# A change to a kernel

A Trainium2 kernel in raw Bass. Each change is traced through the code before it is run; then its result is given, and at the end why.

## The inputs

From the reference program:

~~~python
kernel_name = 'mk_seq_postln_d1_jaxref_r8_af30f6'
~~~

The reference program's inputs, by name, type and shape:

~~~text
L0_attn_x: float32 [2, 512, 256]
L0_attn_W_qkvz: float32 [256, 12288]
L0_attn_W_ba: float32 [256, 64]
L0_attn_conv_w: float32 [8192, 4]
L0_attn_dt_bias: float32 [32]
L0_attn_A_log: float32 [32]
L0_attn_norm_w: float32 [128]
L0_attn_W_out: float32 [4096, 256]
L0_ffn_Wr: float32 [256, 12]
L0_ffn_br: float32 [12]
L0_ffn_w1: float32 [12, 256, 640]
L0_ffn_b1: float32 [12, 640]
L0_ffn_w2: float32 [12, 640, 256]
L0_ffn_b2: float32 [12, 256]
L0_ffn_Wp1: float32 [256, 128]
L0_ffn_bp1: float32 [128]
L0_ffn_Wp2: float32 [128, 1]
L0_ffn_bp2: float32 [1]
~~~

## The kernel

This version passes the check below. Parts that the changes do not touch are left out, as marked.

~~~python
from contextlib import ExitStack
import concourse.bass as bass
from concourse import mybir
from concourse.alu_op_type import AluOpType as ALU
F32 = mybir.dt.float32
F16 = mybir.dt.float16
BF16 = mybir.dt.bfloat16
ACT = mybir.ActivationFunctionType
AX = mybir.AxisListType.X
P = 128
B, S, H = 2, 512, 256
NK, NV, D = 16, 32, 128
R = NV // NK
HT = H // P
M = B * S // P
CH = S // P
U = M * R
TAPS = 4
EPS = 1e-6
LN_EPS = 1e-5
LEVELS = 6
GATES = 6
BETA, NEG_GAMMA, GAMMA, KAPPA, TOTAL, LOGG = range(GATES)
E, TOPK, I = 12, 3, 640
IT = I // P
HP = H // 2
PARTS = [(0, 0), (0, 1), (1, 0)]
SCALE = 64.0
AHEAD = {"project": 2, "z": 1, "inverse": 1, "recur": 0}
def steps(stage, *items):
    return [(stage,) + item for item in items]
def convolve(t):
    return steps("project", ("proj", t), *(("tap", (t, j)) for j in range(1, TAPS)), ("silu", t))
def refine(half):
    return steps("inverse", *((s, g) for s in ("r0", "x1", "r1", "x2", "zT") for g in half))
def chain(stage, names, items):
    return steps(stage, *((name, x) for x in items for name in names))
GATE = chain("inverse", ["gate"], range(4))
INVERSE = chain("inverse", ["start"], range(2)) + [
    x for l in range(LEVELS) for s in ("y", "p", "turn") for x in chain("inverse", [s], [(l, 0), (l, 1)])]
RECUR = chain("recur", ["ks", "solve", "su"], range(CH))[1:]
WINDOWS = [
# ... lines 43 to 51 left out
    (steps("recur", ("power", 0)), 0.558, 0.575),
    (chain("inverse", ["aL"], range(4)), 0.204, 0.259),
    (convolve(0)[:1], 0.124, 0.156),
    (convolve(0)[1:], 0.232, 0.36),
    (convolve(1)[:1], 0.452, 0.484),
    (convolve(1)[1:], 0.484, 0.63),
    (refine((0, 1))[:4], 0.572, 0.646),
    (refine((0, 1))[4:], 0.646, 0.746),
    (refine((2, 3))[:4], 0.711, 0.783),
    (refine((2, 3))[4:], 0.784, 0.891),
    (chain("recur", ["weigh"], range(4)), 0.544, 0.744),
    (chain("recur", ["high"], range(4)), 0.582, 0.802),
    (chain("recur", ["tail"], range(4)), 0.624, 0.86),
    (chain("recur", ["output"], range(4)), 0.637, 0.963),
    (chain("z", ["z"], range(4)), 0.65, 0.885),
    (steps("project", ("tok", 0)), 0.556, 0.574),
# ... lines 68 to 77 left out
    (steps("recur", ("load", "out"), ("split", "out")), 0.135, 0.468),
# ... lines 79 to 83 left out
ORDER = ordered()
RINGS = {"fa": (0, 1), "fd": (2, 3, 4), "ba": (5, 6), "bd": (7,)}
def uses(ring, step, x):
# ... lines 87 to 96 left out
    if step == "start":
        return [("x0", x)] if ring == "fa" else []
    if step in ("y", "p"):
        return [(step,) + x] if ring == "fd" else []
    if step == "turn":
        return [("turn",) + x] if ring == "fa" else []
    if step in ("x1", "r1", "x2"):
        return [(step, x)] if ring == "fd" else []
    if step in ("r0", "zT"):
        return [(step, x)] if ring == "fa" else []
    if step in ("z", "solve"):
        return [(step, x)] if ring == "ba" else []
    if step == "ks":
        return [("ks", x)] if ring == "bd" else []
    if step == "su":
# ... lines 112 to 117 left out
def of_iteration(ring, n):
    return [(stage, use) for stage, step, x in ORDER if 0 <= n + AHEAD[stage] < NK for use in uses(ring, step, x)]
LISTS = {(ring, n): of_iteration(ring, n) for ring in RINGS for n in range(-2, NK)}
STARTS = {(ring, n): sum(len(LISTS[ring, i]) for i in range(-2, n)) for ring in RINGS for n in range(-2, NK)}
STAGE = {use: stage for ring in RINGS for stage, use in LISTS[ring, 1]}
def ordinal(ring, n, use):
    ahead = AHEAD[STAGE[use]]
    if isinstance(n, int):
        return STARTS[ring, n - ahead], LISTS[ring, n - ahead].index((STAGE[use], use))
    full = len(LISTS[ring, 1])
    return n * full + (STARTS[ring, 1] - (ahead + 1) * full), LISTS[ring, 1].index((STAGE[use], use))
def attention(nc, ins, y_tok, const, ones, bank):
    with ExitStack() as ctx:
        def sb(name, shape, dtype=F32):
            return ctx.enter_context(nc.sbuf_tensor(name, shape, dtype))
        def sem(name):
            return ctx.enter_context(nc.semaphore(name))
# ... lines 135 to 148 left out
        half = sb("half", [P, U])
        q_tok = sb("q_tok", [P, M, P])
        k_tok = sb("k_tok", [P, 2, M, P])
        v_tok = sb("v_tok", [P, 2, M, R, P])
        kT = sb("kT", [P, 2, M, P])
        qT = sb("qT", [P, M, P])
        work = sb("work", [P, 2, 4, P])
        qg, gl = work[:, 0], work[:, 1]
        IX = work
        qgT = sb("qgT", [P, 2, U, P])
        decay = sb("decay", [P, 2, 2, R, P])
        kkm = sb("kkm", [P, 2, 2, P])
        pT = sb("pT", [P, 2, U, P])
        aT = sb("aT", [P, U, P])
        aH = sb("aH", [P, U, P], F16)
        aL = sb("aL", [P, U, P], F16)
        ident16 = sb("ident16", [P, P], F16)
        minus16 = sb("minus16", [P, P], F16)
        X0 = sb("X0", [P, U, P], F16)
        Z0 = sb("Z0", [P, U, P], F16)
        Y = sb("Y", [P, 2, U // 2, P // 2], F16)
        res0 = Y[:].rearrange("p h u k -> p h (u k)").rearrange("p h (j d) -> p h j d", j=4)
        res1 = Y[:].bitcast(BF16).rearrange("p h u k -> p h (u k)").rearrange("p h (j d) -> p h j d", j=4)
        X1 = sb("X1", [P, 2, 4, P])
        Z = sb("Z", [P, U, P])
        zs = sb("zs", [P, U, P])
        kd = sb("kd", [P, 2, B, R, P])
        rh = sb("rh", [P, B, R, P])
        dl = sb("dl", [P, B, R, P])
        St = sb("St", [P, B, R, P])
# ... lines 179 to 190 left out
        ident, strict, upper, lower, first = (const[:, i] for i in range(5))
# ... lines 192 to 198 left out
        made, gate_step = sem("made"), sem("gate_step")
        fa_full, fa_evac, fd_full, fd_evac = map(sem, ("fa_full", "fa_evac", "fd_full", "fd_evac"))
        ba_full, ba_evac, bd_full, bd_evac = map(sem, ("ba_full", "ba_evac", "bd_full", "bd_evac"))
        gc_ready, tap_done, silu_done, sq_done = map(sem, ("gc_ready", "tap_done", "silu_done", "sq_done"))
        rs_ready, qg_ready, gl_ready, p_ready, z0_ready = map(sem, (
            "rs_ready", "qg_ready", "gl_ready", "p_ready", "z0_ready"))
        aL_ready, kd_ready, sq_out, sum_done, rso_ready, gated, kq_masked, aH_ready, ix_ready = map(sem, (
            "aL_ready", "kd_ready", "sq_out", "sum_done", "rso_ready", "gated", "kq_masked",
            "aH_ready", "ix_ready"))
        def fa(n, *use):
            before, k = ordinal("fa", n, use)
            return before + k
        def fd(n, *use):
            before, k = ordinal("fd", n, use)
            return before + k
        def ba(n, *use):
            before, k = ordinal("ba", n, use)
            return before + k
        def bd(n, *use):
            before, k = ordinal("bd", n, use)
            return before + k
        def place(ring, n, use):
            return bank[:, RINGS[ring][ordinal(ring, n, use)[1] % len(RINGS[ring])]]
        def fa_bank(n, *use):
            return place("fa", n, use)
        def fd_bank(n, *use):
            return place("fd", n, use)
        def ba_bank(n, *use):
            return place("ba", n, use)
        def bd_bank(n, *use):
            return place("bd", n, use)
        def half16(x):
            return x.bitcast(F16).rearrange("p (u t) -> p u t", u=8)
        def quads(x):
            return x.rearrange("p (a c) -> p a c", a=4)
        def run(eng, todo):
            def walk(n, par, known):
                for stage, step, arg in ORDER:
                    k = AHEAD[stage]
                    if (stage, step) in todo and (not known or 0 <= n + k < NK):
                        todo[stage, step](n + k, (par + k) % 2, arg)
            for n in (-2, -1, 0):
                walk(n, n % 2, True)
            with eng.Fori(0, (NK - 4) // 2) as i:
                walk(i * 2 + 1, 1, False)
                walk(i * 2 + 2, 0, False)
            for n in (NK - 3, NK - 2, NK - 1):
                walk(n, n % 2, True)
        with nc.Block() as block:
# ... lines 248 to 284 left out
            def _(pe):
# ... lines 286 to 293 left out
                def take_fa(n, *use):
                    return take("fa", fa_evac, n, use)
                def take_fd(n, *use):
                    return take("fd", fd_evac, n, use)
                def take_ba(n, *use):
                    return take("ba", ba_evac, n, use)
                def take_bd(n, *use):
                    return take("bd", bd_evac, n, use)
# ... lines 302 to 346 left out
                def turn_kq(n, par, _):
                    for name, rows, t in (("kT", k_tok[:, par], 1), ("qT", q_tok, 0)):
                        for h in range(2):
                            pe.wait_ge(fd_evac, fd(n, "tok", t, h) + 1)
                            out = take_fa(n, name, h)
                            for j in range(4):
                                last = turn(out[:, j * P:(j + 1) * P], rows[:, 4 * h + j], ident)
                            last.then_inc(fa_full, 1)
                def gate(n, par, g):
                    out = take_fa(n, "decay", g)
                    pe.wait_ge(gl_ready, 4 * n + g + 1)
                    for j in range(4):
                        last = mm(out[:, j * P:(j + 1) * P], gl[:, j], upper, start=True, stop=True)
                    last.then_inc(fa_full, 1)
                    out = take_fa(n, "qg", g)
                    pe.wait_ge(qg_ready, 4 * n + g + 1)
                    for j in range(4):
                        last = turn(out[:, j * P:(j + 1) * P], qg[:, j], ident)
                    last.then_inc(fa_full, 1)
                    out = take_fd(n, "kk", g)
                    pe.wait_ge(fa_evac, fa(n, "qT", g // 2) + 1)
                    for j in range(2):
                        m = 2 * g + j
                        mm(out[:, j * 2 * P:j * 2 * P + P], kT[:, par, m], kT[:, par, m], start=True, stop=True)
                        last = mm(out[:, j * 2 * P + P:(j + 1) * 2 * P], kT[:, par, m], qT[:, m],
                                  start=True, stop=True)
                    last.then_inc(fd_full, 1)
# ... lines 374 to 392 left out
                def p_level(n, par, lh):
                    l, h = lh
                    out = take_fd(n, "p", l, h)
                    pe.wait_ge(fd_evac, fd(n, "y", l, h) + 1)
                    if l:
                        pe.wait_ge(fa_evac, fa(n, "turn", l - 1, h) + 1)
                    for j in range(8):
                        last = mm(out[:, j * 64:(j + 1) * 64], Z0[:, 8 * h + j], Y[:, h, j], start=True, stop=True)
                    last.then_inc(fd_full, 1)
                def turn_level(n, par, lh):
                    l, h = lh
                    out = half16(take_fa(n, "turn", l, h))
                    pe.wait_ge(fd_evac, fd(n, "p", l, h) + 1)
                    for j in range(8):
                        last = turn(out[:, j], X0[:, 8 * h + j], ident16[:])
                    last.then_inc(fa_full, 1)
                def r0(n, par, g):
                    out = take_fa(n, "r0", g)
                    pe.wait_ge(aL_ready, 4 * n + g + 1)
                    for j in range(4):
                        u, at = 4 * g + j, slice(j * P, (j + 1) * P)
                        mm(out[:, at], aH[:, u], X0[:, u], start=True, stop=False)
                        mm(out[:, at], aL[:, u], X0[:, u], start=False, stop=False)
                        mm(out[:, at], ident16[:], X0[:, u], start=False, stop=False)
                        last = mm(out[:, at], minus16[:], ident16[:], start=False, stop=True)
                    last.then_inc(fa_full, 1)
                def step_x(n, g, name, res):
                    out = take_fd(n, name, g)
                    if name == "x1":
                        pe.wait_ge(fa_evac, fa(n, "r0", g) + 1)
                    else:
                        pe.wait_ge(fd_evac, fd(n, "r1", g) + 1)
                    for j in range(4):
                        last = mm(out[:, j * P:(j + 1) * P], Z0[:, 4 * g + j], res[:, g % 2, j], start=True, stop=True)
                    last.then_inc(fd_full, 1)
                def x1(n, par, g):
                    step_x(n, g, "x1", res0)
                def r1(n, par, g):
                    out = take_fd(n, "r1", g)
                    pe.wait_ge(fd_evac, fd(n, "x1", g) + 1)
                    for j in range(4):
                        last = mm(out[:, j * P:(j + 1) * P], aT[:, 4 * g + j], X1[:, g % 2, j], start=True, stop=True)
                    last.then_inc(fd_full, 1)
                def x2(n, par, g):
                    step_x(n, g, "x2", res1)
                def turn_z(n, par, g):
                    out = take_fa(n, "zT", g)
                    pe.wait_ge(fd_evac, fd(n, "x2", g) + 1)
                    for j in range(4):
                        last = turn(out[:, j * P:(j + 1) * P], X1[:, g % 2, j], ident)
                    last.then_inc(fa_full, 1)
                def z(n, par, i):
                    if i == 0:
                        pe.wait_ge(z_low, n + 1)
                    out = take_ba(n, "z", i)
                    for j in range(2):
                        m = 2 * i + j
                        for a in range(HT):
                            for k, (x, w) in enumerate(PARTS):
                                last = mm(out[:, j * 256:(j + 1) * 256], x16[:, x, a, m * P:(m + 1) * P], z16[:, w, a, :],
                                          start=(a == k == 0), stop=(a == HT - 1 and k == len(PARTS) - 1))
                    last.then_inc(ba_full, 1)
                def seqs(c):
                    return [(b, r, (b * CH + c) * R + r, slice((b * R + r) * P, (b * R + r + 1) * P))
                            for b in range(B) for r in range(R)]
                def ks(n, par, c):
                    out = take_bd(n, "ks", c)
                    for b in range(B):
                        last = mm(out[:, b * 2 * P:(b + 1) * 2 * P], kT[:, par, b * CH + c],
                                  St[:, b].rearrange("p r d -> p (r d)"), start=True, stop=True)
                    last.then_inc(bd_full, 1)
                    out = take_ba(n, "out", c)
                    for b, r, u, at in seqs(c):
                        mm(out[:, at], qgT[:, par, u], St[:, b, r], start=(b == r == 0), stop=False,
                           skip_group_check=True)
                def solve(n, par, c):
                    out = take_ba(n, "solve", c)
                    if c:
                        pe.wait_ge(bd_evac, bd(n, "ks", c) + 1)
                    else:
                        pe.wait_ge(fa_evac, fa(n, "zT", 3) + 1)
                    for b, r, u, at in seqs(c):
                        last = mm(out[:, at], Z[:, u], rh[:, b, r] if c else v_tok[:, par, b * CH + c, r],
                                  start=True, stop=True)
                    last.then_inc(ba_full, 1)
                def su(n, par, c):
                    if c < CH - 1:
                        out = take_bd(n, "su", c)
                        pe.wait_ge(kd_ready, (CH - 1) * n + c + 1)
                    pe.wait_ge(ba_evac, ba(n, "solve", c) + 1)
                    if c < CH - 1:
                        for b, r, u, at in seqs(c):
# ... lines 485 to 491 left out
                def tail(n, par, g):
# ... lines 493 to 497 left out
                    last.then_inc(ba_full, 1)
                def output(n, par, g):
                    if g == 0:
                        pe.wait_ge(out_low, n + 1)
# ... lines 502 to 506 left out
                                last = mm(out[:, j * H:(j + 1) * H], oT[:, g % 2, o, 2 * j + r], out16[:, w, r, :],
                                          start=(r == i == 0), stop=(r == R - 1 and i == len(PARTS) - 1))
                    last.then_inc(bd_full, 1)
                run(pe, {("project", "proj"): proj, ("project", "tok"): tok, ("project", "v"): turn_v,
                         ("project", "kq"): turn_kq, ("inverse", "gate"): gate, ("inverse", "start"): start,
                         ("inverse", "y"): y_level, ("inverse", "p"): p_level, ("inverse", "turn"): turn_level,
                         ("inverse", "r0"): r0, ("inverse", "x1"): x1, ("inverse", "r1"): r1,
                         ("inverse", "x2"): x2, ("inverse", "zT"): turn_z, ("z", "z"): z,
                         ("recur", "ks"): ks, ("recur", "solve"): solve, ("recur", "su"): su,
                         ("recur", "tail"): tail, ("recur", "output"): output})
            @block.scalar
            def _(act):
                do = nc.scalar.activation
                ba_v = con[:, 0, 0:512].rearrange("p (m n k) -> p m n k", m=M, n=NK)
                gsc = con[:, 1].rearrange("p (i m n r) -> p i m n r", i=4, m=M, n=NK)
                act.wait_ge(x_in, 48)
                do(x16[:, 0], xT, ACT.Copy).then_inc(x16_high, 1)
                act.wait_ge(x16_low, 2)
                act.wait_ge(made, 2)
                act.wait_ge(gate_step, 2)
                do(gsc[:, 0], ba_v[:, :, :, 0:R], ACT.Exp, scale=-1.0).then_inc(gate_step, 1)
                act.wait_ge(gate_step, 5)
                do(gsc[:, 2], gsc[:, 2], ACT.Exp, scale=-1.0).then_inc(gate_step, 1)
                act.wait_ge(gate_step, 6)
                do(gsc[:, 2], gsc[:, 2], ACT.Ln, bias=1.0).then_inc(gate_step, 1)
# ... lines 532 to 556 left out
                def split(n, par, which):
# ... lines 558 to 567 left out
                    else:
                        act.wait_ge(wo_in, 16 * n + 16)
                        if not isinstance(n, int) or n:
                            act.wait_ge(bd_full, bd(n - 1, "op", 3) + 1)
                        do(out16[:, 0], w_out, ACT.Copy, scale=normw[:, 0:1]).then_inc(out_high, 1)
                def silu(n, par, t):
                    act.wait_ge(tap_done, 12 * n + 3 * t + 3)
# ... lines 575 to 578 left out
                            .then_inc(sq_done, 1)
                def evac_v(n, par, rh):
                    r, h = rh
                    act.wait_ge(fa_full, fa(n, "v", r, h) + 1)
                    do(v_tok[:, par, 4 * h:4 * h + 4, r], quads(fa_bank(n, "v", r, h)), ACT.Copy).then_inc(fa_evac, 1)
                def turn_kq(n, par, _):
                    if not isinstance(n, int) or n:
                        act.wait_ge(fd_evac, fd(n - 1, "r1", 3) + 1)
                    for name, dst in (("kT", kT[:, par]), ("qT", qT)):
                        for h in range(2):
                            act.wait_ge(fa_full, fa(n, name, h) + 1)
                            do(dst[:, 4 * h:4 * h + 4], quads(fa_bank(n, name, h)), ACT.Copy).then_inc(fa_evac, 1)
                    act.wait_ge(gc_ready, n + 1)
                    act.wait_ge(fd_evac, fd(n, "tok", 0, 1) + 1)
                    decayed_queries(n, par, 0)
                def decayed_queries(n, par, g):
# ... lines 595 to 598 left out
                def gate(n, par, g):
                    act.wait_ge(fa_full, fa(n, "decay", g) + 1)
                    if not isinstance(n, int) or n or g >= 2:
                        act.wait_ge(p_ready, 4 * n + g - 1)
                    do(decay[:, g % 2].rearrange("p m r t -> p (m r t)"), fa_bank(n, "decay", g), ACT.Exp)\
                        .then_inc(fa_evac, 1)
                    act.wait_ge(fa_full, fa(n, "qg", g) + 1)
                    do(qgT[:, par, 4 * g:4 * g + 4], quads(fa_bank(n, "qg", g)), ACT.Copy).then_inc(fa_evac, 1)
                    if g < 3:
                        decayed_queries(n, par, g + 1)
                    if g:
                        high_part(n, g - 1)
                def high_part(n, g):
                    act.wait_ge(fd_evac, fd(n, "kk", g) + 1)
                    do(aH[:, 4 * g:4 * g + 4], aT[:, 4 * g:4 * g + 4], ACT.Copy).then_inc(aH_ready, 1)
                def start(n, par, h):
                    act.wait_ge(fa_full, fa(n, "x0", h) + 1)
                    do(X0[:, 8 * h:8 * h + 8], half16(fa_bank(n, "x0", h)), ACT.Copy).then_inc(fa_evac, 1)
                    if h == 0:
                        high_part(n, 3)
                def turn_level(n, par, lh):
                    l, h = lh
                    b = 2 ** (l + 1)
                    act.wait_ge(fa_full, fa(n, "turn", l, h) + 1)
                    src = fa_bank(n, "turn", l, h).bitcast(F16).rearrange("p (q w b) -> p q w b", w=2, b=b)[:, :, 1]
                    dst = Z0[:, 8 * h:8 * h + 8].rearrange("p u t -> p (u t)")\
                        .rearrange("p (q w b) -> p q w b", w=2, b=b)[:, :, 1]
                    do(dst, src, ACT.Copy).then_inc(fa_evac, 1)
                def r0(n, par, g):
                    act.wait_ge(fa_full, fa(n, "r0", g) + 1)
                    do(res0[:, g % 2], quads(fa_bank(n, "r0", g)), ACT.Copy, scale=-1.0).then_inc(fa_evac, 1)
                def turn_z(n, par, g):
                    act.wait_ge(fa_full, fa(n, "zT", g) + 1)
                    if not isinstance(n, int) or n:
                        act.wait_ge(ba_full, ba(n - 1, "solve", CH - 1) + 1)
                    do(Z[:, 4 * g:4 * g + 4], quads(fa_bank(n, "zT", g)), ACT.Copy).then_inc(fa_evac, 1)
                def z(n, par, i):
                    act.wait_ge(ba_full, ba(n, "z", i) + 1)
                    if not isinstance(n, int) or n:
                        act.wait_ge(ba_full, ba(n - 1, "oT", i) + 1)
                    do(zs[:, 4 * i:4 * i + 4], quads(ba_bank(n, "z", i)), ACT.Silu, scale=1.0 / SCALE).then_inc(ba_evac, 1)
                def solve(n, par, c):
                    act.wait_ge(ba_full, ba(n, "solve", c) + 1)
                    for b in range(B):
                        for r in range(R):
# ... lines 644 to 646 left out
                    last.then_inc(ba_evac, 1)
                def su(n, par, c):
                    act.wait_ge(ba_full, ba(n, "out", c) + 1)
                    src = ba_bank(n, "out", c).rearrange("p (b r d) -> p b r d", b=B, r=R)
                    if not isinstance(n, int) or n or c >= 2:
                        act.wait_ge(sum_done, 5 * n + c - 1)
                    do(sqo[:, c % 2], src, ACT.Square).then_inc(sq_out, 1)
                    dst = oo[:].rearrange("p (b c r) d -> p b c r d", b=B, c=CH)[:, :, c]
                    do(dst, src, ACT.Copy).then_inc(ba_evac, 1)
                def weigh(n, par, g):
                    act.wait_ge(gated, 4 * n + g + 1)
                    do(oo16[:, g, 0], oo[:, 4 * g:4 * g + 4], ACT.Copy).then_inc(oo_high, 1)
                def tail(n, par, g):
                    act.wait_ge(ba_full, ba(n, "oT", g) + 1)
                    do(oT[:, g % 2].rearrange("p k u d -> p (k u) d"), half16(ba_bank(n, "oT", g)), ACT.Copy)\
                        .then_inc(ba_evac, 1)
                run(act, {("project", "proj"): proj, ("project", "silu"): silu, ("project", "v"): evac_v,
                          ("project", "kq"): turn_kq, ("inverse", "gate"): gate, ("inverse", "start"): start,
                          ("inverse", "turn"): turn_level, ("inverse", "r0"): r0, ("inverse", "zT"): turn_z, ("z", "z"): z,
                          ("recur", "solve"): solve, ("recur", "su"): su, ("recur", "high"): weigh, ("recur", "tail"): tail,
                          ("project", "split"): split, ("z", "split"): split, ("recur", "split"): split})
            @block.vector
            def _(dve):
                tt, ts, stt = nc.vector.tensor_tensor, nc.vector.tensor_scalar, nc.vector.scalar_tensor_tensor
                nc.vector.memset(ones[:], 1.0).then_inc(made, 1)
# ... lines 672 to 675 left out
                dve.wait_ge(x16_high, 1)
                tt(x16[:, 1], xT, x16[:, 0], ALU.subtract).then_inc(x16_low, 1)
                dve.wait_ge(gate_in, 48)
                ts(normw[:], normw[:], SCALE, None, ALU.mult).then_inc(x16_low, 1)
# ... lines 680 to 751 left out
                def gate(n, par, g):
                    dve.wait_ge(fd_full, fd(n, "kk", g) + 1)
                    dve.wait_ge(fa_evac, fa(n, "decay", g) + 1)
                    kk = fd_bank(n, "kk", g).rearrange("p (m k t) -> p m k t", m=2, k=2)
                    if not isinstance(n, int) or n or g:
                        dve.wait_ge(p_ready, 4 * n + g)
                    tt(kkm[:], kk, const[:, 1:3].unsqueeze(1).broadcast_to([P, 2, 2, P]), ALU.mult)\
                        .then_inc(kq_masked, 1)
                    dve.wait_ge(kq_masked, 4 * n + g + 1)
                    for j in range(4):
                        u = 4 * g + j
                        last = stt(out=aT[:, u], in0=kkm[:, j // 2, 0], scalar=gc[:, par, BETA, u // 2, u % 2:u % 2 + 1],
                                   in1=decay[:, g % 2, j // 2, j % 2], op0=ALU.mult, op1=ALU.mult)
                    last.then_inc(fd_evac, 1)
                    Zg = Z0[:, 4 * g:4 * g + 4]
                    dve.wait_ge(fd_evac, fd(n, "kk", g) + 1)
                    tt(Zg, aT[:, 4 * g:4 * g + 4], first.unsqueeze(1).broadcast_to([P, 4, P]), ALU.mult)\
                        .then_inc(z0_ready, 1)
                    dve.wait_ge(z0_ready, 8 * n + 2 * g + 1)
                    tt(Zg, Zg, ident16[:].unsqueeze(1).broadcast_to([P, 4, P]), ALU.add).then_inc(z0_ready, 1)
                def y_level(n, par, lh):
                    l, h = lh
                    dve.wait_ge(fd_full, fd(n, "y", l, h) + 1)
                    tt(Y[:, h], fd_bank(n, "y", l, h).rearrange("p (u k) -> p u k", u=8),
                       ymask[:, l].unsqueeze(1).broadcast_to([P, 8, P // 2]), ALU.mult).then_inc(fd_evac, 1)
                def p_level(n, par, lh):
                    l, h = lh
                    b = 2 ** (l + 1)
                    dve.wait_ge(fd_full, fd(n, "p", l, h) + 1)
                    x = X0[:, 8 * h:8 * h + 8].rearrange("p u t -> p (u t)")\
                        .rearrange("p (q w b) -> p q w b", w=2, b=b)[:, :, 0]
                    tt(x, x, fd_bank(n, "p", l, h).rearrange("p (q b) -> p q b", b=b), ALU.subtract)\
                        .then_inc(fd_evac, 1)
                def x1(n, par, g):
                    dve.wait_ge(fd_full, fd(n, "x1", g) + 1)
                    if not isinstance(n, int) or n or g >= 2:
                        dve.wait_ge(fa_full, fa(n, "zT", g - 2) + 1 if g >= 2 else fa(n - 1, "zT", g + 2) + 1)
                    tt(X1[:, g % 2], X0[:, 4 * g:4 * g + 4], quads(fd_bank(n, "x1", g)), ALU.add).then_inc(fd_evac, 1)
                def r1(n, par, g):
                    dve.wait_ge(fd_full, fd(n, "r1", g) + 1)
                    dve.wait_ge(ix_ready, 4 * n + g + 1)
                    tt(res1[:, g % 2], IX[:, g % 2], quads(fd_bank(n, "r1", g)), ALU.subtract).then_inc(fd_evac, 1)
                def x2(n, par, g):
                    dve.wait_ge(fd_full, fd(n, "x2", g) + 1)
                    tt(X1[:, g % 2], X1[:, g % 2], quads(fd_bank(n, "x2", g)), ALU.add).then_inc(fd_evac, 1)
                def ks(n, par, c):
                    dve.wait_ge(bd_full, bd(n, "ks", c) + 1)
                    for b in range(B):
                        for r in range(R):
                            m = b * CH + c
                            at = slice((b * R + r) * P, (b * R + r + 1) * P)
                            last = stt(out=rh[:, b, r], in0=bd_bank(n, "ks", c)[:, at],
                                       scalar=gc[:, par, NEG_GAMMA, m, r:r + 1], in1=v_tok[:, par, m, r],
                                       op0=ALU.mult, op1=ALU.add)
                    last.then_inc(bd_evac, 1)
                def su(n, par, c):
                    if c < CH - 1:
                        dve.wait_ge(bd_full, bd(n, "su", c) + 1)
                        if c == 0:
                            nc.vector.tensor_copy(St[:].rearrange("p b r d -> p (b r d)"), bd_bank(n, "su", c))\
# ... lines 812 to 831 left out
                def weigh(n, par, g):
                    if g == 0:
                        dve.wait_ge(rso_ready, n + 2)
                        dve.wait_ge(ba_evac, ba(n, "out", CH - 1) + 1)
                    for j in range(4):
                        u = 4 * g + j
                        last = stt(out=oo[:, u], in0=oo[:, u], scalar=rso[:, u:u + 1], in1=zs[:, u],
                                   op0=ALU.mult, op1=ALU.mult)
                    last.then_inc(gated, 1)
                def output(n, par, g):
                    dve.wait_ge(bd_full, bd(n, "op", g) + 1)
                    dst = acc[:, 2 * g:2 * g + 2].rearrange("p m h -> p (m h)")
                    stt(out=dst, in0=bd_bank(n, "op", g), scalar=1.0 / SCALE, in1=dst, op0=ALU.mult, op1=ALU.add)\
                        .then_inc(bd_evac, 1)
                run(dve, {("project", "split"): split, ("z", "split"): split, ("recur", "split"): split,
                          ("project", "tap"): tap, ("project", "tok"): tok, ("inverse", "gate"): gate,
                          ("inverse", "y"): y_level, ("inverse", "p"): p_level,
                          ("inverse", "x1"): x1, ("inverse", "r1"): r1, ("inverse", "x2"): x2,
                          ("recur", "ks"): ks, ("recur", "su"): su, ("recur", "weigh"): weigh, ("recur", "output"): output})
            @block.gpsimd
            def _(pool):
                tt = nc.gpsimd.tensor_tensor
                nc.gpsimd.memset(half[:], -0.5).then_inc(rso_ready, 1)
                pool.wait_ge(rso_ready, 1)
                pool.wait_ge(gate_in, 48)
                pool.wait_ge(const_in, 32)
                def tok(n, par, t):
                    pool.wait_ge(fd_evac, fd(n, "norm", t) + 1)
                    tt(rs[:, t], ss[:, t], half[:, 0:M], ALU.pow).then_inc(rs_ready, 1)
                def decay_operand(n, par, g):
                    if not isinstance(n, int) or n or g:
                        pool.wait_ge(fa_full, fa(n, "decay", g - 1) + 1 if g else fa(n - 1, "decay", 3) + 1)
                    tt(gl.rearrange("p (m r) d -> p m r d", m=2),
                       lower.unsqueeze(1).unsqueeze(1).broadcast_to([P, 2, R, P]),
                       gc[:, par, LOGG, 2 * g:2 * g + 2].unsqueeze(3).broadcast_to([P, 2, R, P]), ALU.mult)\
                        .then_inc(gl_ready, 1)
                def turn_kq(n, par, _):
                    pool.wait_ge(gc_ready, n + 1)
                    if not isinstance(n, int) or n:
                        pool.wait_ge(fd_evac, fd(n - 1, "r1", 3) + 1)
                    decay_operand(n, par, 0)
                def gate(n, par, g):
                    if g < 3:
                        decay_operand(n, par, g + 1)
                    pool.wait_ge(fa_evac, fa(n, "decay", g) + 1)
                    pool.wait_ge(kq_masked, 4 * n + g + 1)
                    tt(pT[:, par, 4 * g:4 * g + 4].rearrange("p (m r) d -> p m r d", m=2),
                       kkm[:, :, 1].unsqueeze(2).broadcast_to([P, 2, R, P]), decay[:, g % 2], ALU.mult).then_inc(p_ready, 1)
                def low_part(n, par, g):
                    pool.wait_ge(aH_ready, 4 * n + g + 1)
                    tt(aL[:, 4 * g:4 * g + 4], aT[:, 4 * g:4 * g + 4], aH[:, 4 * g:4 * g + 4], ALU.subtract)\
                        .then_inc(aL_ready, 1)
                def x1(n, par, g):
                    pool.wait_ge(fd_evac, fd(n, "x1", g) + 1)
                    tt(IX[:, g % 2], ident.unsqueeze(1).broadcast_to([P, 4, P]), X1[:, g % 2], ALU.subtract)\
                        .then_inc(ix_ready, 1)
                def decayed_keys(n, par, c):
                    if c < CH - 1:
                        if not isinstance(n, int) or n or c >= 2:
                            pool.wait_ge(bd_full, bd(n, "su", c - 2) + 1 if c >= 2 else bd(n - 1, "su", 2 - c) + 1)
                        tt(kd[:, c % 2],
                           k_tok[:, par].rearrange("p (b c) d -> p b c d", b=B)[:, :, c].unsqueeze(2)
                           .broadcast_to([P, B, R, P]),
                           gc[:, par, KAPPA].rearrange("p (b c) r -> p b c r", b=B)[:, :, c].unsqueeze(3)
                           .broadcast_to([P, B, R, P]), ALU.mult).then_inc(kd_ready, 1)
                def z(n, par, i):
                    if i == 3:
                        pool.wait_ge(gc_ready, n + 1)
                        decayed_keys(n, par, 0)
                        decayed_keys(n, par, 1)
                def solve(n, par, c):
                    if c == 2:
                        decayed_keys(n, par, 2)
                def low_outputs(n, par, g):
                    pool.wait_ge(oo_high, 4 * n + g + 1)
                    tt(oo16[:, g, 1], oo[:, 4 * g:4 * g + 4], oo16[:, g, 0], ALU.subtract).then_inc(oo_low, 1)
                def power(n, par, _):
                    pool.wait_ge(sum_done, 5 * n + 5)
                    tt(rso[:], sso[:], half[:], ALU.pow).then_inc(rso_ready, 1)
                run(pool, {("project", "tok"): tok, ("project", "kq"): turn_kq, ("inverse", "gate"): gate,
                           ("inverse", "aL"): low_part, ("inverse", "x1"): x1, ("z", "z"): z, ("recur", "solve"): solve,
                           ("recur", "power"): power, ("recur", "high"): low_outputs})
H32 = 5
FFN_H = [(t, h) for t in range(IT) for h in range(2)]
FFN_O = list(range(M // 2))
def feed_forward(nc, ins, y, const, ones, bank, out_dram):
    with ExitStack() as ctx:
        def sb(name, shape, dtype=F32):
            return ctx.enter_context(nc.sbuf_tensor(name, shape, dtype))
        def sem(name):
            return ctx.enter_context(nc.semaphore(name))
# ... lines 923 to 947 left out
        before = sb("before", [P, E, E])
        rank = sb("rank", [P, M, E])
        weigh = sb("weigh", [P, 2, M, E])
# ... lines 951 to 960 left out
        ident = const[:, 0]
# ... lines 962 to 969 left out
        HK, OK = len(FFN_H), len(FFN_O)
        def h_bank(k):
            return bank[:, k % 2]
        def o_bank(k):
            return bank[:, 2 + k % 2]
# ... lines 975 to 987 left out
        def pow_chunks(pool, base):
            pool.wait_ge(norm_step, base + M + 2)
            nc.gpsimd.tensor_tensor(rstd[:], rstd[:], power[:], ALU.pow).then_inc(norm_step, 1)
# ... lines 991 to 1183 left out
                def split1(n, par):
                    split(n, w1_high, w1_low, w1_16, w1, par)
                def split2(n, par):
                    split(n, w2_high, w2_low, w2_16, w2, par)
                split1(0, 0)
                split1(1, 1)
                def per_expert(x):
                    return x.unsqueeze(2).broadcast_to([P, M, E])
# ... lines 1192 to 1286 left out
            def _(pool):
                nc.gpsimd.memset(power[:], -0.5).then_inc(power_made, 1)
                pool.wait_ge(power_made, 1)
                pow_chunks(pool, 0)
                tt = nc.gpsimd.tensor_tensor
                for g in range(4):
                    pool.wait_ge(y16_high, g + 1)
                    at = slice(2 * g * P, (2 * g + 2) * P)
                    tt(y16[:, 1, :, at], yT[:, :, at], y16[:, 0, :, at], ALU.subtract).then_inc(y16_low, 1)
                def first(n, par):
                    for k, (t, h) in enumerate(FFN_H):
                        pool.wait_ge(h_evac, n * HK + k + 1)
                        at = slice(h * S, (h + 1) * S)
                        tt(h16[:, par, 1, t, at], h32[:, k % H32], h16[:, par, 0, t, at], ALU.subtract)\
                            .then_inc(h_low, 1)
                with pool.Fori(0, E // 2) as i:
                    first(i * 2, 0)
                    first(i * 2 + 1, 1)
                pow_chunks(pool, M + 3)
def program(nc, ins, out):
    with ExitStack() as ctx:
        y = ctx.enter_context(nc.sbuf_tensor("y", [P, M, H], F32))
        const = ctx.enter_context(nc.sbuf_tensor("const_sb", [P, 5, P], F32))
        ones = ctx.enter_context(nc.sbuf_tensor("ones", [P, P], F32))
        bank = ctx.enter_context(nc.psum_tensor("bank", [P, 8, 512], F32))
        attention(nc, ins, y, const, ones, bank)
        feed_forward(nc, ins, y, const, ones, bank, out)
# ... lines 1314 to 1324 left out
def kernel(**inputs):
# ... lines 1326 to 1328 left out
    def attn(name):
        return np.ascontiguousarray(inputs["L0_attn_" + name])
    def ffn(name):
        return np.ascontiguousarray(inputs["L0_ffn_" + name])
# ... lines 1333 to 1346 left out
    ins = {k: nc.dram_tensor("in_" + k, a.shape, F32, kind="ExternalInput").ap() for k, a in arrays.items()}
    out = nc.dram_tensor("out_dram", (B, S, H), F32, kind="ExternalOutput").ap()
# ... lines 1349 to 1352 left out
~~~

## The check

Each version is built for the chip and then run in the instruction-level simulator with its race detector on. The run must end, and the outputs must be finite and agree with the reference within bounds. A version can fail by a data race, a semaphore race, a deadlock, NaN or inf, wrong values, a read of memory that it has not written, or a refusal by the build. The simulator fills memory that was never written with NaN and refuses most reads of bytes that still belong to an earlier tile.

## Change 1, to the kernel above

~~~diff
--- before.py
+++ after.py
@@ -32,7 +32,7 @@
 def convolve(t):
     return steps("project", ("proj", t), *(("tap", (t, j)) for j in range(1, TAPS)), ("silu", t))
 def refine(half):
-    return steps("inverse", *((s, g) for s in ("r0", "x1", "r1", "x2", "zT") for g in half))
+    return steps("inverse", *((s, g) for s in ("res", "once", "Z") for g in half))
 def chain(stage, names, items):
     return steps(stage, *((name, x) for x in items for name in names))
 GATE = chain("inverse", ["gate"], range(4))
@@ -55,10 +55,10 @@
     (convolve(0)[1:], 0.232, 0.36),
     (convolve(1)[:1], 0.452, 0.484),
     (convolve(1)[1:], 0.484, 0.63),
-    (refine((0, 1))[:4], 0.572, 0.646),
-    (refine((0, 1))[4:], 0.646, 0.746),
-    (refine((2, 3))[:4], 0.711, 0.783),
-    (refine((2, 3))[4:], 0.784, 0.891),
+    (refine((0, 1))[:2], 0.572, 0.646),
+    (refine((0, 1))[2:], 0.646, 0.746),
+    (refine((2, 3))[:2], 0.711, 0.783),
+    (refine((2, 3))[2:], 0.784, 0.891),
     (chain("recur", ["weigh"], range(4)), 0.544, 0.744),
     (chain("recur", ["high"], range(4)), 0.582, 0.802),
     (chain("recur", ["tail"], range(4)), 0.624, 0.86),
@@ -100,9 +100,9 @@
         return [(step,) + x] if ring == "fd" else []
     if step == "turn":
         return [("turn",) + x] if ring == "fa" else []
-    if step in ("x1", "r1", "x2"):
+    if step == "res":
         return [(step, x)] if ring == "fd" else []
-    if step in ("r0", "zT"):
+    if step in ("once", "Z"):
         return [(step, x)] if ring == "fa" else []
     if step in ("z", "solve"):
         return [(step, x)] if ring == "ba" else []
@@ -154,7 +154,6 @@
         qT = sb("qT", [P, M, P])
         work = sb("work", [P, 2, 4, P])
         qg, gl = work[:, 0], work[:, 1]
-        IX = work
         qgT = sb("qgT", [P, 2, U, P])
         decay = sb("decay", [P, 2, 2, R, P])
         kkm = sb("kkm", [P, 2, 2, P])
@@ -168,8 +167,8 @@
         Z0 = sb("Z0", [P, U, P], F16)
         Y = sb("Y", [P, 2, U // 2, P // 2], F16)
         res0 = Y[:].rearrange("p h u k -> p h (u k)").rearrange("p h (j d) -> p h j d", j=4)
-        res1 = Y[:].bitcast(BF16).rearrange("p h u k -> p h (u k)").rearrange("p h (j d) -> p h j d", j=4)
-        X1 = sb("X1", [P, 2, 4, P])
+        res1 = sb("res1", [P, 2, 4, P], BF16)
+        once = sb("once", [P, 2, 4, P], F16)
         Z = sb("Z", [P, U, P])
         zs = sb("zs", [P, U, P])
         kd = sb("kd", [P, 2, B, R, P])
@@ -202,9 +201,9 @@
         gc_ready, tap_done, silu_done, sq_done = map(sem, ("gc_ready", "tap_done", "silu_done", "sq_done"))
         rs_ready, qg_ready, gl_ready, p_ready, z0_ready = map(sem, (
             "rs_ready", "qg_ready", "gl_ready", "p_ready", "z0_ready"))
-        aL_ready, kd_ready, sq_out, sum_done, rso_ready, gated, kq_masked, aH_ready, ix_ready = map(sem, (
+        aL_ready, kd_ready, sq_out, sum_done, rso_ready, gated, kq_masked, aH_ready, res_high = map(sem, (
             "aL_ready", "kd_ready", "sq_out", "sum_done", "rso_ready", "gated", "kq_masked",
-            "aH_ready", "ix_ready"))
+            "aH_ready", "res_high"))
         def fa(n, *use):
             before, k = ordinal("fa", n, use)
             return before + k
@@ -406,40 +405,33 @@
                     for j in range(8):
                         last = turn(out[:, j], X0[:, 8 * h + j], ident16[:])
                     last.then_inc(fa_full, 1)
-                def r0(n, par, g):
-                    out = take_fa(n, "r0", g)
+                def residual(n, par, g):
+                    out = take_fd(n, "res", g)
                     pe.wait_ge(aL_ready, 4 * n + g + 1)
+                    pe.wait_ge(fa_evac, fa(n, "turn", LEVELS - 1, g // 2) + 1)
                     for j in range(4):
                         u, at = 4 * g + j, slice(j * P, (j + 1) * P)
                         mm(out[:, at], aH[:, u], X0[:, u], start=True, stop=False)
                         mm(out[:, at], aL[:, u], X0[:, u], start=False, stop=False)
                         mm(out[:, at], ident16[:], X0[:, u], start=False, stop=False)
                         last = mm(out[:, at], minus16[:], ident16[:], start=False, stop=True)
+                    last.then_inc(fd_full, 1)
+                def apply_once(n, par, g):
+                    out = take_fa(n, "once", g)
+                    pe.wait_ge(res_high, 4 * n + g + 1)
+                    for j in range(4):
+                        last = mm(out[:, j * P:(j + 1) * P], res0[:, g % 2, j], Z0[:, 4 * g + j], start=True, stop=True)
                     last.then_inc(fa_full, 1)
-                def step_x(n, g, name, res):
-                    out = take_fd(n, name, g)
-                    if name == "x1":
-                        pe.wait_ge(fa_evac, fa(n, "r0", g) + 1)
-                    else:
-                        pe.wait_ge(fd_evac, fd(n, "r1", g) + 1)
+                def finish_z(n, par, g):
+                    out = take_fa(n, "Z", g)
+                    pe.wait_ge(fd_evac, fd(n, "res", g) + 1)
+                    pe.wait_ge(fa_evac, fa(n, "once", g) + 1)
                     for j in range(4):
-                        last = mm(out[:, j * P:(j + 1) * P], Z0[:, 4 * g + j], res[:, g % 2, j], start=True, stop=True)
-                    last.then_inc(fd_full, 1)
-                def x1(n, par, g):
-                    step_x(n, g, "x1", res0)
-                def r1(n, par, g):
-                    out = take_fd(n, "r1", g)
-                    pe.wait_ge(fd_evac, fd(n, "x1", g) + 1)
-                    for j in range(4):
-                        last = mm(out[:, j * P:(j + 1) * P], aT[:, 4 * g + j], X1[:, g % 2, j], start=True, stop=True)
-                    last.then_inc(fd_full, 1)
-                def x2(n, par, g):
-                    step_x(n, g, "x2", res1)
-                def turn_z(n, par, g):
-                    out = take_fa(n, "zT", g)
-                    pe.wait_ge(fd_evac, fd(n, "x2", g) + 1)
-                    for j in range(4):
-                        last = turn(out[:, j * P:(j + 1) * P], X1[:, g % 2, j], ident)
+                        u, at = 4 * g + j, slice(j * P, (j + 1) * P)
+                        mm(out[:, at], res0[:, g % 2, j], once[:, g % 2, j], start=True, stop=False)
+                        mm(out[:, at], res1[:, g % 2, j], Z0[:, u], start=False, stop=False)
+                        mm(out[:, at], res0[:, g % 2, j], Z0[:, u], start=False, stop=False)
+                        last = mm(out[:, at], ident16[:], Z0[:, u], start=False, stop=True)
                     last.then_inc(fa_full, 1)
                 def z(n, par, i):
                     if i == 0:
@@ -470,7 +462,7 @@
                     if c:
                         pe.wait_ge(bd_evac, bd(n, "ks", c) + 1)
                     else:
-                        pe.wait_ge(fa_evac, fa(n, "zT", 3) + 1)
+                        pe.wait_ge(fa_evac, fa(n, "Z", 3) + 1)
                     for b, r, u, at in seqs(c):
                         last = mm(out[:, at], Z[:, u], rh[:, b, r] if c else v_tok[:, par, b * CH + c, r],
                                   start=True, stop=True)
@@ -510,8 +502,8 @@
                 run(pe, {("project", "proj"): proj, ("project", "tok"): tok, ("project", "v"): turn_v,
                          ("project", "kq"): turn_kq, ("inverse", "gate"): gate, ("inverse", "start"): start,
                          ("inverse", "y"): y_level, ("inverse", "p"): p_level, ("inverse", "turn"): turn_level,
-                         ("inverse", "r0"): r0, ("inverse", "x1"): x1, ("inverse", "r1"): r1,
-                         ("inverse", "x2"): x2, ("inverse", "zT"): turn_z, ("z", "z"): z,
+                         ("inverse", "res"): residual, ("inverse", "once"): apply_once, ("inverse", "Z"): finish_z,
+                         ("z", "z"): z,
                          ("recur", "ks"): ks, ("recur", "solve"): solve, ("recur", "su"): su,
                          ("recur", "tail"): tail, ("recur", "output"): output})
             @block.scalar
@@ -582,8 +574,6 @@
                     act.wait_ge(fa_full, fa(n, "v", r, h) + 1)
                     do(v_tok[:, par, 4 * h:4 * h + 4, r], quads(fa_bank(n, "v", r, h)), ACT.Copy).then_inc(fa_evac, 1)
                 def turn_kq(n, par, _):
-                    if not isinstance(n, int) or n:
-                        act.wait_ge(fd_evac, fd(n - 1, "r1", 3) + 1)
                     for name, dst in (("kT", kT[:, par]), ("qT", qT)):
                         for h in range(2):
                             act.wait_ge(fa_full, fa(n, name, h) + 1)
@@ -624,14 +614,21 @@
                     dst = Z0[:, 8 * h:8 * h + 8].rearrange("p u t -> p (u t)")\
                         .rearrange("p (q w b) -> p q w b", w=2, b=b)[:, :, 1]
                     do(dst, src, ACT.Copy).then_inc(fa_evac, 1)
-                def r0(n, par, g):
-                    act.wait_ge(fa_full, fa(n, "r0", g) + 1)
-                    do(res0[:, g % 2], quads(fa_bank(n, "r0", g)), ACT.Copy, scale=-1.0).then_inc(fa_evac, 1)
-                def turn_z(n, par, g):
-                    act.wait_ge(fa_full, fa(n, "zT", g) + 1)
+                def residual(n, par, g):
+                    act.wait_ge(fd_full, fd(n, "res", g) + 1)
+                    if g >= 2:
+                        act.wait_ge(fa_full, fa(n, "Z", g - 2) + 1)
+                    do(res0[:, g % 2], quads(fd_bank(n, "res", g)), ACT.Copy, scale=-1.0).then_inc(res_high, 1)
+                def apply_once(n, par, g):
+                    act.wait_ge(fa_full, fa(n, "once", g) + 1)
+                    if g >= 2:
+                        act.wait_ge(fa_full, fa(n, "Z", g - 2) + 1)
+                    do(once[:, g % 2], quads(fa_bank(n, "once", g)), ACT.Copy).then_inc(fa_evac, 1)
+                def finish_z(n, par, g):
+                    act.wait_ge(fa_full, fa(n, "Z", g) + 1)
                     if not isinstance(n, int) or n:
                         act.wait_ge(ba_full, ba(n - 1, "solve", CH - 1) + 1)
-                    do(Z[:, 4 * g:4 * g + 4], quads(fa_bank(n, "zT", g)), ACT.Copy).then_inc(fa_evac, 1)
+                    do(Z[:, 4 * g:4 * g + 4], quads(fa_bank(n, "Z", g)), ACT.Copy).then_inc(fa_evac, 1)
                 def z(n, par, i):
                     act.wait_ge(ba_full, ba(n, "z", i) + 1)
                     if not isinstance(n, int) or n:
@@ -662,7 +659,8 @@
                         .then_inc(ba_evac, 1)
                 run(act, {("project", "proj"): proj, ("project", "silu"): silu, ("project", "v"): evac_v,
                           ("project", "kq"): turn_kq, ("inverse", "gate"): gate, ("inverse", "start"): start,
-                          ("inverse", "turn"): turn_level, ("inverse", "r0"): r0, ("inverse", "zT"): turn_z, ("z", "z"): z,
+                          ("inverse", "turn"): turn_level, ("inverse", "res"): residual, ("inverse", "once"): apply_once,
+                          ("inverse", "Z"): finish_z, ("z", "z"): z,
                           ("recur", "solve"): solve, ("recur", "su"): su, ("recur", "high"): weigh, ("recur", "tail"): tail,
                           ("project", "split"): split, ("z", "split"): split, ("recur", "split"): split})
             @block.vector
@@ -782,18 +780,12 @@
                         .rearrange("p (q w b) -> p q w b", w=2, b=b)[:, :, 0]
                     tt(x, x, fd_bank(n, "p", l, h).rearrange("p (q b) -> p q b", b=b), ALU.subtract)\
                         .then_inc(fd_evac, 1)
-                def x1(n, par, g):
-                    dve.wait_ge(fd_full, fd(n, "x1", g) + 1)
-                    if not isinstance(n, int) or n or g >= 2:
-                        dve.wait_ge(fa_full, fa(n, "zT", g - 2) + 1 if g >= 2 else fa(n - 1, "zT", g + 2) + 1)
-                    tt(X1[:, g % 2], X0[:, 4 * g:4 * g + 4], quads(fd_bank(n, "x1", g)), ALU.add).then_inc(fd_evac, 1)
-                def r1(n, par, g):
-                    dve.wait_ge(fd_full, fd(n, "r1", g) + 1)
-                    dve.wait_ge(ix_ready, 4 * n + g + 1)
-                    tt(res1[:, g % 2], IX[:, g % 2], quads(fd_bank(n, "r1", g)), ALU.subtract).then_inc(fd_evac, 1)
-                def x2(n, par, g):
-                    dve.wait_ge(fd_full, fd(n, "x2", g) + 1)
-                    tt(X1[:, g % 2], X1[:, g % 2], quads(fd_bank(n, "x2", g)), ALU.add).then_inc(fd_evac, 1)
+                def residual(n, par, g):
+                    dve.wait_ge(res_high, 4 * n + g + 1)
+                    if g >= 2:
+                        dve.wait_ge(fa_full, fa(n, "Z", g - 2) + 1)
+                    stt(out=res1[:, g % 2], in0=quads(fd_bank(n, "res", g)), scalar=-1.0, in1=res0[:, g % 2],
+                        op0=ALU.mult, op1=ALU.subtract).then_inc(fd_evac, 1)
                 def ks(n, par, c):
                     dve.wait_ge(bd_full, bd(n, "ks", c) + 1)
                     for b in range(B):
@@ -846,8 +838,7 @@
                 run(dve, {("project", "split"): split, ("z", "split"): split, ("recur", "split"): split,
                           ("project", "tap"): tap, ("project", "tok"): tok, ("inverse", "gate"): gate,
                           ("inverse", "y"): y_level, ("inverse", "p"): p_level,
-                          ("inverse", "x1"): x1, ("inverse", "r1"): r1, ("inverse", "x2"): x2,
-                          ("recur", "ks"): ks, ("recur", "su"): su, ("recur", "weigh"): weigh, ("recur", "output"): output})
+                          ("inverse", "res"): residual, ("recur", "ks"): ks, ("recur", "su"): su, ("recur", "weigh"): weigh, ("recur", "output"): output})
             @block.gpsimd
             def _(pool):
                 tt = nc.gpsimd.tensor_tensor
@@ -867,8 +858,6 @@
                         .then_inc(gl_ready, 1)
                 def turn_kq(n, par, _):
                     pool.wait_ge(gc_ready, n + 1)
-                    if not isinstance(n, int) or n:
-                        pool.wait_ge(fd_evac, fd(n - 1, "r1", 3) + 1)
                     decay_operand(n, par, 0)
                 def gate(n, par, g):
                     if g < 3:
@@ -881,10 +870,6 @@
                     pool.wait_ge(aH_ready, 4 * n + g + 1)
                     tt(aL[:, 4 * g:4 * g + 4], aT[:, 4 * g:4 * g + 4], aH[:, 4 * g:4 * g + 4], ALU.subtract)\
                         .then_inc(aL_ready, 1)
-                def x1(n, par, g):
-                    pool.wait_ge(fd_evac, fd(n, "x1", g) + 1)
-                    tt(IX[:, g % 2], ident.unsqueeze(1).broadcast_to([P, 4, P]), X1[:, g % 2], ALU.subtract)\
-                        .then_inc(ix_ready, 1)
                 def decayed_keys(n, par, c):
                     if c < CH - 1:
                         if not isinstance(n, int) or n or c >= 2:
@@ -909,7 +894,7 @@
                     pool.wait_ge(sum_done, 5 * n + 5)
                     tt(rso[:], sso[:], half[:], ALU.pow).then_inc(rso_ready, 1)
                 run(pool, {("project", "tok"): tok, ("project", "kq"): turn_kq, ("inverse", "gate"): gate,
-                           ("inverse", "aL"): low_part, ("inverse", "x1"): x1, ("z", "z"): z, ("recur", "solve"): solve,
+                           ("inverse", "aL"): low_part, ("z", "z"): z, ("recur", "solve"): solve,
                            ("recur", "power"): power, ("recur", "high"): low_outputs})
 H32 = 5
 FFN_H = [(t, h) for t in range(IT) for h in range(2)]
~~~

### Trace

**Step 1. The hunks in order.**
- `refine`, `WINDOWS`: five steps per g become `res`, `once`, `Z`. Slices become `[:2]` and `[2:]`, times kept.
- `uses`: `res` in ring fd (banks 2 to 4), `once` and `Z` in fa (banks 0 and 1).
- Buffers: `IX` and `X1` go. `res1` leaves `Y` and becomes its own BF16 tensor; `once` is new F16; `res0` still views `Y`.
- `ix_ready` becomes `res_high`.
- PE: `residual`, `apply_once`, `finish_z` replace five functions. `solve` waits on `Z`.
- ACT: the `r1` wait leaves `turn_kq`; three evacuations are written.
- DVE: `x1`, `r1`, `x2` become one `stt`.
- Pool: `x1` and the `r1` wait go.

**Step 2. Space and dtypes.** `X1` held 2·4·128·4 = 4096 bytes per partition. `res1` and `once` take 2048 each, so the sum is unchanged. All matmuls write fp32 PSUM from SBUF operands. The pair `res1` (BF16) with `Z0` (F16) existed before with the roles exchanged. The DVE `stt` has one PSUM input and one SBUF input, within the Trainium skill's PSUM rule of at most one tensor input from PSUM.

**Step 3. The algebra.** With `mm` as lhsT.T @ rhs, `residual` forms A·X0 + X0 − I, provided `minus16` is the negated identity (its writer is left out). ACT stores the negative, E, rounded, in `res0`. The DVE `stt` gives (in0·−1) − res0 = E − E_hi in `res1`; the sign is right. `once` = E_hi^T·Z0, with Z0 = X0^T. `finish_z` adds E_hi^T·once + E_lo^T·Z0 + E_hi^T·Z0 + Z0, which is Z0 + E^T·Z0 + (E^T)²·Z0. The old path gave X1 = X0 + X0·E, then X1 + X0·E², then its transpose: the same series. What is lost is the fp32 `aT` in the second residual; the split aH+aL leaves about 2^-22 relative, or a few 1e-8 where aL is subnormal. Rounding `once` affects only a term of size E², so its error is about E²·2^-11. This does not look like a visible value change.

**Step 4. Accumulation groups in one bank.** Does `start=True` at j=1 hurt j=0? It clears bits over the bank, as the Trainium skill's PSUM page states, but the four matmuls of j=0 are finished by then and no later one adds there. Closed by the loop nesting in `finish_z` and `residual`.

**Step 5. Ring arithmetic.** fa had r0 and zT, 8 per iteration, and now has once and Z, also 8. fd loses x1, r1, x2 (12) and gains res (4): minus 8, not a multiple of 3. `place` takes the index within the iteration modulo 3, so does the bank sequence break at an iteration boundary? `take` is left out. The old lists already could not all be aligned: n=−2 holds only project uses, Q of them, while the full list was Q + 4 kk + 24 y/p + 12 = Q + 40. Q and Q+40 cannot both be multiples of 3, so the passing code already had a boundary where the rotation did not continue. `ordinal` returns `before` and `k` apart, which fits a boundary treatment. No printed line shows a break, though this rests partly on the unseen `take`.

**Step 6. `res0` over `Y`.** ACT writes `res0[:, 0]` after `fd_full` of `res` 0. PE issued `p` (5,0) and (5,1), the last readers of both halves of Y, earlier; the Trainium skill's tensor engine page says matmuls complete in program order. For g=2 the old contents of slot 0 are read by PE in `once` 0 and `Z` 0 and by DVE in `stt` 0. ACT waits `fa(n, "Z", 0) + 1`; `finish_z` 0 itself waited `fd_evac` of `res` 0, which closes the DVE read too. At n+1, DVE writes Y after `fd_full` of `y`, behind all Z matmuls of n.

**Step 7. `res1` and `once`.** DVE writes slot 0 for g=2 after `Z` 0 is full; for g=0 of n+1 it waits `res_high` 4(n+1)+1, raised by ACT after `fd_full`, which PE raises after Z 3 of n. ACT writes `once` for g=2 after Z 0 is full, and for g=0 of n+1 after a later PE increment. First reads: `apply_once` waits `res_high` 4n+g+1 for `res0`; `finish_z` waits `fd_evac` for `res1` and `fa_evac` for `once`. Every byte is written first.

**Step 8. Two readers of one PSUM bank.** ACT and DVE both read the `res` bank. Can they collide or can PE overwrite one? DVE first does `wait_ge(res_high, 4n+g+1)`, raised on completion of the ACT read, and only DVE's `stt` increments `fd_evac`. The reads are serial and the bank is released after the second. `res_high` counts 1 to 4 at n=0, 29 to 32 at n=7, 61 to 64 at n=15, all from ACT.

**Step 9. X0, Z0, aH, aL, aT.** `residual` waits `aL_ready` and `fa_evac` of turn (5, g//2); that turn waited `fd_evac` of `p`, so X0 is final. Z0 is written by that ACT evacuation, also covered. At n+1, DVE `gate` writes aT and Z0 after `fd_full` of `kk`, behind PE's Z 3. The aT readers in ACT and Pool are covered by aH_ready, then aL_ready, then PE.

**Step 10. The removed `r1` waits.** They kept `work` from being overwritten while `IX` lived there. What remains there? `qg` for g=0 of n: its last reader is PE's transpose of g=3 of n−1, and ACT waited `fa(n, "qg", g) + 1` in that `gate`. `gl`: `decay_operand` still waits `fa(n - 1, "decay", 3) + 1`. The kT and qT writes wait `fa_full` from PE, and the old wait on r1 3 forced `kq` late in the order, after the gate matmuls that read qT and the ks of n−2. Nothing else hung on the removed waits.

**Step 11. Deadlock through overlapping windows.** Windows 0.646–0.746 and 0.711–0.783 overlap, and `ordered` is left out, so `res` 2 may precede `Z` 0. ACT and DVE would then stop for Z 0. PE's `residual` 2 waits on neither; it continues to `Z` 0, which needs `fd_evac` of `res` 0, `fa_evac` of `once` 0, and an fa bank. The bank two uses back was evacuated before ACT stopped. `Z` 0 then fills and both go on. `once` 2 lies in the window that starts at 0.784, after Z 0 and Z 1. For `solve`, `Z` 3 is evacuated after `solve` (n−1, 3), earlier in the order as before.

**Step 12. Weighing.** No fault was found. The riskiest new access is ACT's rewriting of `res0[:, g % 2]` at g=2 while DVE might still read it; it is closed by the wait on `fa(n, "Z", g - 2) + 1` together with `finish_z`'s wait on `fd_evac`. What stays open is the unseen `take` with the changed fd count, and the tolerance. The forecast is a pass.

Verdict before the run: it passes the check (chance of passing: 86 in 100).

### Result

The version passed the check. It also gave the right result on a Trainium2 chip.

## Why change 1 passed

A near version failed with a data race:

~~~text
RaceCondition: Single-core race (core 0)
READ(Y) without proper synchronization with prior op WRITE(Y) which is DVE instruction #102, but this READ is only synchronized with DVE instructions through #101.
Prior Instruction I-8995 : DVE TensorScalarPtr wait:S[res_high]>=1 out=[dt.bfloat16@Y_set:[[1024, 128], [1, 512]]] in=[dt.float32@bank_set+1536:[[4096, 128], [1, 512]], -1, dt.float16@Y_set:[[1024, 128], [1, 512]]] op0=AluOpType.mult reverse0=False op1=AluOpType.subtract reverse1=False apply_transpose=False is_tensor_scalar_addr=False is_scalar_tensor_tensor=True is_tensor_tensor_scan=False negate_second_output=False  update:S[fd_evac]++1
[cut]
~~~

From that version to this one:

~~~diff
--- before.py
+++ after.py
@@ -168,5 +168,5 @@
         Y = sb("Y", [P, 2, U // 2, P // 2], F16)
         res0 = Y[:].rearrange("p h u k -> p h (u k)").rearrange("p h (j d) -> p h j d", j=4)
-        res1 = Y[:].bitcast(BF16).rearrange("p h u k -> p h (u k)").rearrange("p h (j d) -> p h j d", j=4)
+        res1 = sb("res1", [P, 2, 4, P], BF16)
         once = sb("once", [P, 2, 4, P], F16)
         Z = sb("Z", [P, U, P])
~~~

The easiest place to break is two residual parts sharing bytes. ACT writes `res0[:, g % 2]` and raises `res_high`. PE's `apply_once` waits only for `res_high` (plus its bank), and reads `res0`. DVE waits for the same `res_high` and writes `res1[:, g % 2]`. Nothing orders those two. They are safe because `res1 = sb("res1", [P, 2, 4, P], BF16)` owns its bytes.

In the near version `res1` was `Y[:].bitcast(BF16)` in the shape of `res0`, so both names covered the same bytes. The message shows DVE's `stt` waiting `S[res_high]>=1`, reading fp16 from `Y_set` and writing bf16 over it. The racing READ(Y) was synchronized only through DVE #101, not #102. The reader is not named; likely it is `apply_once`, since `finish_z` waits for `fd_evac`. Even ordered, `finish_z` would find the high part overwritten (not run).

The deciding rule, from the code and message: a read and the other engine's write to those bytes must be ordered one after the other, as by a wait that covers the earlier access. In the kernel before the change the same overlay was safe. PE read `res0` in `x1`, and DVE wrote `res1` only after `fd_full` of `r1`, which PE issued later.

The trace in hindsight. Steps 6 and 7 carry the pass: slot reuse, first reads and waits. They never state that `apply_once` and DVE's `stt` are unordered and safe only because `res1` left `Y`; step 1 merely notes the move, and step 12 ranks another access as riskiest. Step 1, "replace five functions": six are removed, `step_x` included (five steps). Step 5 rests on the unseen `take`, steps 10 and 11 on the unseen `ordered`; step 10's "after the gate matmuls" can be inferred: the old ACT `turn_kq` waited for `r1` 3, which PE reaches only after ACT evacuated `r0` 3, and `r0` 3 comes after all gates. Only "the ks of n−2" is a guess, as the places of `kq` and `ks` are not printed. The counts in steps 2, 5 and 8 hold. The pass settles the doubts about fd count and tolerance for the tested inputs.

To carry over. When a change splits a value into two parts that live at once, check that the second part's buffer does not overlay the first, and that every reader of the first is ordered, before or after, against any engine's write to those bytes.
